# A change to a kernel

A Trainium2 kernel in raw Bass. Each change is traced through the code before it is run; then its result is given, and at the end why.

## The inputs

From the reference program:

~~~python
kernel_name = 'mk_adaln_ffn_d2_seqx_r4_f29fa9'
~~~

The reference program's inputs, by name, type and shape:

~~~text
x: float32 [8, 256, 1024]
condB_thresholds: float32 [8]
condB_deltas: float32 [8]
condB_zeropoints: float32 [8]
itok_B_0_2: int32 [8]
L0_ffn_router_w: float32 [4, 1024]
L0_ffn_A: float32 [4, 16, 1024]
L0_ffn_B: float32 [4, 1024, 16]
L1_cond_W: float32 [1024, 1024]
L1_cond_lora_A: float32 [5, 1024, 32]
L1_cond_lora_B_w: float32 [1024, 32]
L1_ffn_gate: float32 [8, 16]
L1_ffn_kernel: float32 [1024, 1024]
L1_ffn_bias: float32 [1024]
L1_ffn_lora_A: float32 [16, 32, 1024]
L1_ffn_lora_B: float32 [16, 1024, 32]
L1_ffn_lora_A_shared: float32 [32, 1024]
L1_ffn_lora_B_shared: float32 [1024, 32]
~~~

## The kernel

This version passes the check below. Parts that the changes do not touch are left out, as marked.

~~~python
import numpy as np
import concourse.bass as bass
from concourse import mybir
F32 = mybir.dt.float32
F32R = mybir.dt.float32r
I16 = mybir.dt.int16
I32 = mybir.dt.int32
U8 = mybir.dt.uint8
ALU = mybir.AluOpType
ACT = mybir.ActivationFunctionType
AX = mybir.AxisListType.X
P = 128
BATCH = 8
TOK = 256
TT = TOK // P
D = 1024
KT = D // P
G = 8
E, R0 = 4, 16
ER = E * R0
RT = ER + E
R = 32
NL = 16
RG = P // NL
NG = R // RG
LAB = 5
HALF = D // 2
HALVES = 2
STEPS = HALVES * KT
BG = P // R
# ... lines 31 to 33 left out
LORA1 = 0.5
def build(nc, a, out_t, itok):
    arena = [(nc.sbuf_base + 31) // 32 * 32]
    def place(name, shape, dt, at=None, after=0):
        size = int(np.prod(shape[1:])) * mybir.dt.size(dt)
        size = (size + 31) // 32 * 32
        if at is None:
            at = arena[0]
            arena[0] += size
        t = nc.alloc_sbuf_tensor_at(name, shape, dt, offset=at + after)
        return t[:], at
    p_hi, _ = place("p_hi", [P, HALVES, KT, HALF], F32R)
    p_lo, p_lo_at = place("p_lo", [P, HALVES, KT, HALF], F32R)
    p_hi_at = p_lo_at - HALVES * KT * HALF * 4
    half_bytes = KT * HALF * 4
    val, _ = place("val", [P, 3, KT, TOK], F32)
    absx, _ = place("absx", [P, KT, TOK], F32)
    level, _ = place("level", [P, 2, KT, TOK], I16)
    inside, _ = place("inside", [P, 2, KT, TOK], U8)
    xq, _ = place("xq", [P, 2, KT, TOK], F32)
    xbuf, xbuf_at = place("xbuf", [P, 2, KT, TOK], F32)
    x1_hi, x1_at = place("x1_hi", [P, 2, KT, TOK], F32R)
    x1_lo, x1_lo_at = place("x1_lo", [P, 2, KT, TOK], F32R)
    ub, ub_at = place("ub", [P, 2, KT, 2 * R], F32)
    tb, tb_at = place("tb", [2 * R, 2, D], F32)
    uall, _ = place("uall", [P, BATCH, KT, R], F32)
    ra, _ = place("ra", [P, KT, RT], F32)
# ... lines 61 to 68 stand in the diff
    inv, _ = place("inv", [P, G], F32)
    shift, _ = place("shift", [P, G], F32)
    unshift, _ = place("unshift", [P, G], F32)
    width, _ = place("width", [P, G], F32)
    before, _ = place("before", [P, TT, E, E], F32)
    lg, _ = place("lg", [P, TT, E], F32)
    beats, _ = place("beats", [P, TT, E, E], F32)
    ties, _ = place("ties", [P, TT, E, E], F32)
    rank, _ = place("rank", [P, TT, E], F32)
    best, _ = place("best", [P, TT], F32)
    gap, _ = place("gap", [P, TT, E], F32)
    expo, _ = place("expo", [P, TT, E], F32)
    gates, _ = place("gates", [P, TT, E], F32)
    total, _ = place("total", [P, TT], F32)
    idle, _ = place("idle", [P, 1], F32)
    itok_sb, _ = place("itok_sb", [1, BATCH], I32)
# ... lines 85 to 100 stand in the diff
    bdmask, _ = place("bdmask", [P, P], F32, mgt_at)
# ... lines 102 to 111 stand in the diff
    ub_in = [sem("ub_in0"), sem("ub_in1")]
# ... lines 113 to 118 stand in the diff
    vfull, v_made = sem("vfull"), sem("v_made")
    t_made = sem("t_made")
    kfull, k_sum, kp_hi_made, kp_lo_made = sem("kfull"), sem("k_sum"), sem("kp_hi_made"), sem("kp_lo_made")
    w_hi_made, w_lo_made = sem("w_hi_made"), sem("w_lo_made")
    ufull, u_made = sem("ufull"), sem("u_made")
    ofull, p_hi_made, ofree = sem("ofull"), sem("p_hi_made"), sem("ofree")
    abs_made, levels_made, raised = sem("abs_made"), sem("levels_made"), sem("raised")
    valued, masked, merged, q_made = sem("valued"), sem("masked"), sem("merged"), sem("q_made")
    mid_made, gate_step, gap_made, exp_made = sem("mid_made"), sem("gate_step"), sem("gap_made"), sem("exp_made")
    mg_made, mgt_full, mgt_made = sem("mg_made"), sem("mgt_full"), sem("mgt_made")
    dfull, x1_made, x1_hi_made, x1_lo_made = sem("dfull"), sem("x1_made"), sem("x1_hi_made"), sem("x1_lo_made")
    gate_scaled = sem("gate_scaled")
# ... lines 131 to 137 stand in the diff
        return acc(c) if g == 0 else 2 if g % 2 else 1 - acc(c)
    def of_batch(t, u, ahead):
        return 2 * t + u + ahead, (u + ahead) % 2, t + (u + ahead) // 2
    x_v = a["xt"].rearrange("(k p) t -> p k t", p=P)
    out_v = out_t.rearrange("(k p) t -> p k t", p=P)
    w_v = a["w"].rearrange("(o p) (i c) -> i p o c", p=P, c=P)
    k_v = a["k"].rearrange("(o p) (h c) -> h p o c", p=P, c=HALF)
    with nc.allow_non_contiguous_dma(reason="rows of 1 KB and small constants"), nc.Block() as block:
        @block.gpsimd
        def _(pool):
            for c in range(2):
                pool.dma_start(xq[:, c], x_v[:, :, c * TOK:(c + 1) * TOK]).then_inc(xq_in[c], 16)
            with pool.Fori(0, RINGS // 2) as t:
                for u in range(2):
                    c, s, k = of_batch(t, u, 2)
                    pool.wait_ge(levels_made, (c - 1) * G)
# ... lines 154 to 169 stand in the diff
                sp.dma_start(alt[b % BG * R:(b % BG + 1) * R, b // BG],
                             a["alt"][bass.ds(row, 1)].rearrange("o r i -> (o r) i")).then_inc(alt_in, 16)
            for g in range(NG):
# ... lines 173 to 178 stand in the diff
                sp.wait_ge(ufull, min(n, KT))
                sp.dma_start(wst, w_v[n % KT]).then_inc(w_in, 16)
                if n == 1:
                    sp.wait_ge(kp_hi_made, KT)
# ... lines 183 to 204 stand in the diff
            with sp.Fori(0, RINGS // 2) as t:
                for u in range(2):
# ... lines 207 to 212 stand in the diff
            for b in range(RINGS, BATCH):
                store(b, b % 2)
            for s in range(2):
                sp.wait_ge(out_stored[s], 16 * BATCH // 2)
        @block.scalar
        def _(act):
            def magnitude(c, s, k):
                act.wait_ge(xq_in[s], 16 * (k + 1))
                if not (isinstance(c, int) and c == 0):
                    act.wait_ge(q_made, c)
                nc.scalar.activation(absx, xq[:, s], ACT.Abs).then_inc(abs_made, 1)
            def levels(c, s, g):
                if g >= 2:
                    act.wait_ge(raised, c * G + g - 1)
                elif not (isinstance(c, int) and c == 0):
                    act.wait_ge(raised, c * G + g - 1)
                nc.scalar.activation(level[:, g % 2], xq[:, s], ACT.Copy, scale=inv[:, g:g + 1]).then_inc(levels_made, 1)
            def raise_levels(c, s, g):
                act.wait_ge(levels_made, c * G + g + 1)
                first = isinstance(c, int) and c == 0
                if g == 2 and not first:
                    act.wait_ge(mid_made, c)
                elif g >= 3:
                    act.wait_ge(merged, c * (G - 1) + g - 2)
                elif g == 1 and not first:
                    act.wait_ge(merged, c * (G - 1))
                elif g == 0 and not first:
                    act.wait_ge(merged, c * (G - 1) - 1)
# ... lines 241 to 249 stand in the diff
            def weight_hi(n):
# ... lines 251 to 262 stand in the diff
            def v_rows(h):
# ... lines 264 to 311 stand in the diff
            def gated_out(c):
                act.wait_ge(mgt_full, c + 1)
# ... lines 314 to 347 stand in the diff
            batch(RINGS // 2, 0, False, True)
            batch(RINGS // 2, 1, False, False)
        @block.vector
        def _(dve):
            def value(c, s, g):
                dve.wait_ge(raised, c * G + g + 1)
                v = val[:, turn(s, g)]
                nc.vector.tensor_scalar(v, v, width[:, g:g + 1], unshift[:, g:g + 1], ALU.min, ALU.add).then_inc(valued, 1)
# ... lines 356 to 359 left out
            def before_merge(c, g):
                dve.wait_ge(valued, c * G + g + 1)
                dve.wait_ge(masked, c * (G - 1) + g)
                if g >= 2:
                    dve.wait_ge(merged, c * (G - 1) + g - 1)
            def merge(s, g):
                nc.vector.copy_predicated(val[:, acc(s)], inside[:, g % 2], val[:, turn(s, g)]).then_inc(merged, 1)
            def finish(c, s):
                dve.wait_ge(merged, (c + 1) * (G - 1))
                nc.vector.scalar_tensor_tensor(val[:, acc(s)], absx, thr[:, G - 1:G], val[:, acc(s)],
                                               ALU.is_gt, ALU.mult).then_inc(q_made, 1)
            def quant(c, s, g):
                value(c, s, g)
                if g:
                    before_merge(c, g)
                if g + 1 < G:
                    mask(c, g + 1)
                else:
                    nc.vector.memset(idle, 0.0)
                if g:
                    merge(s, g)
                if g + 1 == G:
                    finish(c, s)
            def weight_lo(n):
# ... lines 384 to 390 stand in the diff
                    nc.vector.tensor_tensor(kst[:, o], sbank[o % 2], kst[:, o], ALU.add).then_inc(k_sum, 1)
            def kp_lo_part(h):
                for o in range(KT):
                    dve.wait_ge(kp_hi_made, h * KT + o + 1)
                    nc.vector.tensor_tensor(kp_lo[:, o], kst[:, o], kp_hi[:, o].bitcast(F32), ALU.subtract).then_inc(kp_lo_made, 1)
            dve.wait_ge(consts_in, 16 * N_CONST)
            nc.vector.tensor_tensor(gmix, gate_rep.unsqueeze(2).to_broadcast([P, BATCH, RG]),
                                    gsel.unsqueeze(1).to_broadcast([P, BATCH, RG]), ALU.mult).then_inc(gmix_made, 1)
            nc.vector.max(thr, par[:, 0])
            nc.vector.reciprocal(inv, par[:, 1])
            nc.vector.tensor_scalar(width, par[:, 1], LEVELS, None, ALU.mult)
# ... lines 402 to 429 stand in the diff
                def then(ins):
                    done[0] += 1
                    ins.then_inc(gate_step, 1)
                    dve.wait_ge(gate_step, c * GATE_STEPS + done[0])
                mid = midbank[:, 0:TT * RT].rearrange("p (t m) -> p t m", t=TT)
                dve.wait_ge(mid_made, c + 1)
                then(nc.vector.tensor_copy(lg, mid[:, :, ER:RT]))
                then(nc.vector.reduce_max(best, lg, AX))
                nc.vector.tensor_tensor(gap, lg, best.unsqueeze(2).to_broadcast([P, TT, E]), ALU.subtract).then_inc(gap_made, 1)
                mine = lg.unsqueeze(3).to_broadcast([P, TT, E, E])
                other = lg.unsqueeze(2).to_broadcast([P, TT, E, E])
                then(nc.vector.tensor_tensor(ties, other, mine, ALU.is_equal))
                then(nc.vector.tensor_tensor(ties, ties, before, ALU.mult))
                then(nc.vector.tensor_tensor(beats, other, mine, ALU.is_gt))
                then(nc.vector.tensor_tensor(beats, beats, ties, ALU.add))
                then(nc.vector.reduce_sum(rank, beats, AX))
                dve.wait_ge(exp_made, c + 1)
                then(nc.vector.scalar_tensor_tensor(gates, rank, TOP_K, expo, ALU.is_lt, ALU.mult))
                then(nc.vector.reduce_sum(total, gates, AX))
                then(nc.vector.reciprocal(total, total))
                nc.vector.scalar_tensor_tensor(gates, gates, LORA0, total.unsqueeze(2).to_broadcast([P, TT, E]),
                                               ALU.mult, ALU.mult).then_inc(gate_scaled, 1)
                dve.wait_ge(gate_scaled, c + 1)
                nc.vector.tensor_tensor(mg.rearrange("p t (e r) -> p t e r", e=E), mid[:, :, 0:ER].rearrange("p t (e r) -> p t e r", e=E),
                                        gates.unsqueeze(3).to_broadcast([P, TT, E, R0]), ALU.mult).then_inc(mg_made, 1)
            def x1_sum(c, s, k, p):
                dve.wait_ge(dfull, c * PAIRS + p + 1)
                if p == 0:
                    dve.wait_ge(xbuf_in[s], 16 * (k + 1))
                pair = xbuf[:, s, 2 * p:2 * p + 2].rearrange("p k t -> p (k t)")
                nc.vector.tensor_tensor(pair, sbank[p % 2], pair, ALU.add).then_inc(x1_made, 1)
            def x1_part(c, s, p):
# ... lines 462 to 522 stand in the diff
                       start=True, stop=True).then_inc(kfull, 1)
            def v_product(h):
                pe.wait_ge(k_sum, (h + 1) * KT)
                if h == 0:
                    pe.wait_ge(cbd_made, 1)
                else:
                    pe.wait_ge(v_made, 1)
# ... lines 530 to 537 stand in the diff
                    pe.wait_ge(mg_made, c)
                for t in range(TT):
                    for k in range(KT):
                        last = mm(midbank[:, t * RT:(t + 1) * RT], val[:, acc(s), k, t * P:(t + 1) * P], ra[:, k],
                                  start=k == 0, stop=k == KT - 1)
                last.then_inc(mid_made, 1)
            def gated_turn(c):
                pe.wait_ge(mg_made, c + 1)
# ... lines 546 to 552 stand in the diff
                if not (isinstance(c, int) and c == 0 and p < 2):
                    pe.wait_ge(x1_made, c * PAIRS + p - 1)
                for k in (2 * p, 2 * p + 1):
                    last = mm(sbank[p % 2][:, k % 2 * TOK:(k % 2 + 1) * TOK], ber[:, k * P:(k + 1) * P], mgt, start=True, stop=True)
                last.then_inc(dfull, 1)
            pe.wait_ge(alt_in, 16 * BATCH)
            for n in range(STEPS):
                h, i = divmod(n, KT)
# ... lines 561 to 567 stand in the diff
                        mm(sbank[i % 2][:, 0:BATCH * R], wst[:, o], aefft[:, o], start=o == 0, stop=False)
                    for q in range(BATCH // BG):
                        last = mm(sbank[i % 2][:, q * P:(q + 1) * P], alt[:, q, i * P:(i + 1) * P], cbd[:, q],
                                  start=False, stop=q == BATCH // BG - 1)
                    last.then_inc(ufull, 1)
# ... lines 573 to 596 stand in the diff
                pe.wait_ge(x1_made, (b + 1) * PAIRS)
                pe.wait_ge(ub_in[s], 32 * (sk + 1))
                for k in range(KT):
                    last = mm(zbank[0:2 * R, 0:TOK], ub[:, s, k], xbuf[:, s, k], start=k == 0, stop=k == KT - 1)
                last.then_inc(zfull, 1)
                if follows:
                    mid(n, ns)
# ... lines 604 to 618 stand in the diff
                        if 2 <= j < 2 + PAIRS:
                            layer0(n, j - 2)
            with pe.Fori(0, RINGS // 2) as t:
                for u in range(2):
                    batch(t, u, True)
            batch(RINGS // 2, 0, True)
            batch(RINGS // 2, 1, False)
def kernel(**inputs):
# ... lines 627 to 631 left out
    before = np.broadcast_to((i4[None, :] < i4[:, None]).astype(np.float32), (P, TT, E, E))
    arrays = {
        "xt": c(v["x"].reshape(BATCH * TOK, D).T),
        "par": c(np.broadcast_to(np.stack([v["condB_thresholds"], v["condB_deltas"], v["condB_zeropoints"]]), (P, 3, G))),
        "ra": c(np.concatenate([v["L0_ffn_A"].reshape(ER, D), v["L0_ffn_router_w"]]).reshape(RT, KT, P).transpose(2, 1, 0)),
        "ber": c(v["L0_ffn_B"].transpose(0, 2, 1).reshape(ER, D)),
# ... lines 638 to 640 left out
        "bst": c(v["L1_ffn_lora_B_shared"].T),
        "la": c(v["L1_ffn_lora_A"].transpose(1, 0, 2).reshape(NG, P, D).transpose(1, 0, 2)),
        "lb": c(v["L1_ffn_lora_B"].transpose(2, 0, 1).reshape(NG, P, D).transpose(1, 0, 2)),
        "gate_rep": c(np.tile(v["L1_ffn_gate"].T, (RG, 1))),
        "bw": c(np.tile(v["L1_cond_lora_B_w"].reshape(KT, P, R).transpose(1, 0, 2), (1, 1, BG))),
        "al": c(v["L1_cond_lora_A"].reshape(LAB, KT, P, R).transpose(0, 2, 1, 3)),
        "alt": c(v["L1_cond_lora_A"].transpose(0, 2, 1)),
        "bias": c(v["L1_ffn_bias"].reshape(KT, P).T),
        "gsel": (i16[:, None] // NL == np.arange(RG)[None, :]).astype(np.float32),
        "bdmask": (i16[:, None] // R == i16[None, :] // R).astype(np.float32),
        "ident": np.eye(P, dtype=np.float32),
        "before": c(before),
        "itok": c(v["itok_B_0_2"].reshape(1, BATCH)),
# ... lines 654 to 656 left out
    out_t = nc.dram_tensor("out_t", (D, BATCH * TOK), F32, kind="ExternalOutput").ap()
    itok = aps.pop("itok")
    build(nc, aps, out_t, itok)
    r = run_bass_kernel_spmd(nc, [{f"{k}_in": x for k, x in arrays.items()}], core_ids=[0])
    return c(r.results[0]["out_t"].T).reshape(BATCH, TOK, D)
~~~

## The check

Each version is built for the chip and then run in the instruction-level simulator with its race detector on. The run must end, and the outputs must be finite and agree with the reference within bounds. A version can fail by a data race, a semaphore race, a deadlock, NaN or inf, wrong values, a read of memory that it has not written, or a refusal by the build. The simulator fills memory that was never written with NaN and refuses most reads of bytes that still belong to an earlier tile. The race detector takes semaphore waits and drains, with what follows from them, as order. Queue order serves between TensorE's matmuls and transposes, except in the row-tile case below; on another engine it does not order a compute instruction's write after an earlier compute instruction's read, whatever the distance. It also counts as data races, when nothing orders them, two engines on one PSUM bank and 32-partition quadrant, reads included; two matmuls from different row tiles of one tiling mode into one bank and quadrant; and two Pool instructions in which different Q7 cores both read or both write the same 16 partitions, the cores being counted from each operand's start partition. A wait on an engine's compute instruction covers its earlier compute instructions. Most reads of SBUF or PSUM bytes last written under another tensor's name are refused, padding included.

## Change 1, to the kernel above

~~~diff
--- before.py
+++ after.py
@@ -61,8 +61,8 @@
     ber, _ = place("ber", [ER, D], F32)
     mg, _ = place("mg", [P, TT, ER], F32)
     mgt, mgt_at = place("mgt", [ER, TOK], F32)
-    zt, _ = place("zt", [2 * R, TOK], F32)
-    ident, _ = place("ident", [P, P], F32)
+    zt, zt_at = place("zt", [2 * R, TOK], F32)
+    ident, _ = place("ident", [P, P], F32R)
     bias, _ = place("bias", [P, KT], F32)
     par, _ = place("par", [P, 3, G], F32)
     thr, _ = place("thr", [P, G], F32)
@@ -85,16 +85,18 @@
     gate_rep, _ = place("gate_rep", [P, BATCH], F32)
     gsel, _ = place("gsel", [P, RG], F32)
     gmix, _ = place("gmix", [P, BATCH, RG], F32)
-    kp_hi, _ = place("kp_hi", [P, KT, HALF], F32R, xbuf_at)
-    la, _ = place("la", [P, NG, D], F32, xbuf_at)
-    kp_lo, _ = place("kp_lo", [P, KT, HALF], F32R, x1_at)
-    lb, _ = place("lb", [P, NG, D], F32, x1_at)
-    w_hi, _ = place("w_hi", [P, 2, KT, P], F32R, x1_lo_at)
-    w_lo, _ = place("w_lo", [P, 2, KT, P], F32R, x1_lo_at, 2 * KT * P * 4)
-    wst, _ = place("wst", [P, KT, P], F32, ub_at)
+    la, _ = place("la", [P, NG, D], F32, p_hi_at)
+    lb, _ = place("lb", [P, NG, D], F32, p_lo_at)
     kst, _ = place("kst", [P, KT, HALF], F32, p_hi_at, half_bytes)
     aefft, _ = place("aefft", [P, KT, BATCH * R], F32, p_lo_at, half_bytes)
     alt, _ = place("alt", [P, BATCH // BG, D], F32, p_lo_at, half_bytes + KT * BATCH * R * 4)
+    kp_hi, _ = place("kp_hi", [P, KT, HALF], F32R, x1_at)
+    kp_lo, _ = place("kp_lo", [P, KT, HALF], F32R, x1_lo_at)
+    w_bytes = KT * P * 4
+    w_hi = [place(f"w_hi{i}", [P, KT, P], F32R, xbuf_at, 2 * i * w_bytes)[0] for i in range(2)]
+    w_lo = [place(f"w_lo{i}", [P, KT, P], F32R, xbuf_at, (2 * i + 1) * w_bytes)[0] for i in range(2)]
+    wst, _ = place("wst", [P, KT, P], F32, ub_at)
+    ident_raw, _ = place("ident_raw", [P, P], F32, zt_at)
     tst, _ = place("tst", [P, 2, D], F32, tb_at)
     bw, _ = place("bw", [P, KT, P], F32)
     cbd, _ = place("cbd", [P, BATCH // BG, P], F32)
@@ -102,10 +104,13 @@
     assert arena[0] <= nc.sbuf_usable_end, (arena[0], nc.sbuf_usable_end)
     t_dram = nc.dram_tensor("t_dram", (BATCH, 2 * R, D), F32).ap()
     bank = [nc.alloc_psum_tensor(f"bank{i}", [P, HALF], F32)[:] for i in range(8)]
-    obank, sbank = bank[0:2], bank[2:4]
-    zbank, midbank, mgbank, misc = bank[4], bank[5], bank[6], bank[7]
+    obank, sbank = bank[0:4], bank[4:6]
+    zbank, midbank = bank[6], bank[7]
+    misc = zbank
+    mgbank = midbank[:, HALF // 2:HALF]
     sem = nc.alloc_semaphore
-    consts_in, lora_in, shared_in, itok_in, alt_in = (sem(n) for n in ("consts_in", "lora_in", "shared_in", "itok_in", "alt_in"))
+    consts_in, lora_in, lb_in, shared_in, itok_in, alt_in, ra_in = (
+        sem(n) for n in ("consts_in", "lora_in", "lb_in", "shared_in", "itok_in", "alt_in", "ra_in"))
     xq_in = [sem("xq_in0"), sem("xq_in1")]
     k_in, w_in = sem("k_in"), sem("w_in")
     xbuf_in = [sem("xbuf_in0"), sem("xbuf_in1")]
@@ -113,6 +118,7 @@
     tb_in = [sem("tb_in0"), sem("tb_in1")]
     t_stored, v_stored = [sem("t_stored0"), sem("t_stored1")], sem("v_stored")
     out_stored = [sem("out_stored0"), sem("out_stored1")]
+    ident_made = sem("ident_made")
     tables, table_step, gmix_made = sem("tables"), sem("table_step"), sem("gmix_made")
     sfull, sfree = sem("sfull"), sem("sfree")
     cfull, cbd_made = sem("cfull"), sem("cbd_made")
@@ -131,7 +137,14 @@
     zfull, zt_made = sem("zfull"), sem("zt_made")
     PAIRS = KT // 2
     RINGS = BATCH - 2
-    N_CONST = 12
+    RING = len(obank)
+    N_CONST = 7
+    AHEAD = [(0, 0), (0, 1)]
+    TAKEN = [1, 2, 1, 2, 1, 1, 1, 1, 1, 0, 1, 0, 1, 1, 0, 0]
+    MID0 = 5
+    order = [(c, g) for c in range(2) for g in range(G)][len(AHEAD):]
+    GROUPS = [[order.pop(0) for _ in range(m)] for m in TAKEN]
+    assert not order
     def acc(c):
         return c % 2
     def turn(c, g):
@@ -154,16 +167,19 @@
                     pool.dma_start(xq[:, s], x_v[:, :, bass.ds(c * TOK, TOK)]).then_inc(xq_in[s], 16)
         @block.sync
         def _(sp):
-            for dst, name in ((par, "par"), (gate_rep, "gate_rep"), (gsel, "gsel"), (bdmask, "bdmask"), (ident, "ident"), (before, "before"),
-                              (ra, "ra"), (bias, "bias"), (bw, "bw"), (ber, "ber")):
+            for dst, name in ((par, "par"), (gate_rep, "gate_rep"), (gsel, "gsel"), (bdmask, "bdmask"), (ident_raw, "ident"),
+                              (before, "before"), (bias, "bias")):
                 sp.dma_start(dst, a[name]).then_inc(consts_in, 16)
-            sp.dma_start(tst[2 * R:3 * R, 0], a["as"]).then_inc(consts_in, 16)
-            sp.dma_start(tst[2 * R:3 * R, 1], a["bst"]).then_inc(consts_in, 16)
+            sp.dma_start(la, a["la"]).then_inc(lora_in, 16)
+            sp.dma_start(tst[2 * R:3 * R, 0], a["as"]).then_inc(shared_in, 16)
+            sp.dma_start(tst[2 * R:3 * R, 1], a["bst"]).then_inc(shared_in, 16)
+            sp.dma_start(kst, k_v[0]).then_inc(k_in, 16)
+            sp.dma_start(bw, a["bw"]).then_inc(shared_in, 16)
             sp.dma_start(itok_sb, itok).then_inc(itok_in, 16)
-            sp.dma_start(la, a["la"]).then_inc(lora_in, 16)
-            sp.dma_start(kst, k_v[0]).then_inc(k_in, 16)
-            sp.dma_start(lb, a["lb"]).then_inc(lora_in, 16)
             sp.dma_start(wst, w_v[0]).then_inc(w_in, 16)
+            sp.dma_start(lb, a["lb"]).then_inc(lb_in, 16)
+            sp.dma_start(ra, a["ra"]).then_inc(ra_in, 16)
+            sp.dma_start(ber, a["ber"]).then_inc(ra_in, 16)
             sp.wait_ge(itok_in, 16)
             for b in range(BATCH):
                 row = sp.value_load(itok_sb[0:1, b:b + 1], min_val=0, max_val=LAB - 1)
@@ -173,6 +189,12 @@
                 sp.wait_ge(t_made, 2 * (g + 1))
                 for b in range(BATCH):
                     sp.dma_start(t_dram[b, g * RG:(g + 1) * RG], tst[b * RG:(b + 1) * RG, g % 2]).then_inc(t_stored[g % 2], 16)
+            def adapters(b, s):
+                sp.dma_start(ub[:, s, :, 0:R], uall[:, bass.ds(b, 1)].rearrange("p o k r -> p (o k) r")).then_inc(ub_in[s], 16)
+                row = sp.value_load(itok_sb[0:1, bass.ds(b, 1)], min_val=0, max_val=LAB - 1)
+                sp.dma_start(ub[:, s, :, R:2 * R], a["al"][bass.ds(row, 1)].rearrange("o p k r -> p (o k) r")).then_inc(ub_in[s], 16)
+            def rows(b, s):
+                sp.dma_start(tb[:, s], t_dram[bass.ds(b, 1)].rearrange("o r d -> (o r) d")).then_inc(tb_in[s], 16)
             for n in range(1, STEPS):
                 sp.wait_ge(w_hi_made, n)
                 sp.wait_ge(w_lo_made, n)
@@ -183,22 +205,24 @@
                     sp.wait_ge(kp_lo_made, KT)
                     sp.wait_ge(vfull, 1)
                     sp.dma_start(kst, k_v[1]).then_inc(k_in, 16)
-            sp.wait_ge(v_made, HALVES)
-            for b in range(BATCH):
-                sp.dma_start(t_dram[b, R:2 * R], tst[3 * R:4 * R, 0]).then_inc(v_stored, 16)
-            for s in range(2):
-                sp.wait_ge(t_stored[s], 16 * BATCH * NG // 2)
-            sp.wait_ge(v_stored, 16 * BATCH)
-            sp.wait_ge(ofull, STEPS)
-            def adapters(b, s):
-                sp.dma_start(ub[:, s, :, 0:R], uall[:, bass.ds(b, 1)].rearrange("p o k r -> p (o k) r")).then_inc(ub_in[s], 16)
-                row = sp.value_load(itok_sb[0:1, bass.ds(b, 1)], min_val=0, max_val=LAB - 1)
-                sp.dma_start(ub[:, s, :, R:2 * R], a["al"][bass.ds(row, 1)].rearrange("o p k r -> p (o k) r")).then_inc(ub_in[s], 16)
-                sp.dma_start(tb[:, s], t_dram[bass.ds(b, 1)].rearrange("o r d -> (o r) d")).then_inc(tb_in[s], 16)
+                if n == KT + 1:
+                    sp.wait_ge(v_made, HALVES)
+                    for b in range(BATCH):
+                        sp.dma_start(t_dram[b, R:2 * R], tst[3 * R:4 * R, 0]).then_inc(v_stored, 16)
+                if n == KT + 2:
+                    for s in range(2):
+                        sp.wait_ge(t_stored[s], 16 * BATCH * NG // 2)
+                    sp.wait_ge(v_stored, 16 * BATCH)
+                    for b in range(2):
+                        rows(b, b)
+            sp.wait_ge(w_hi_made, STEPS)
+            sp.wait_ge(w_lo_made, STEPS)
             sp.wait_ge(u_made, KT)
             for b in range(2):
+                adapters(b, b)
+            for b in range(2):
+                sp.wait_ge(ofull, STEPS - 1 + b)
                 sp.dma_start(xbuf[:, b], x_v[:, :, b * TOK:(b + 1) * TOK]).then_inc(xbuf_in[b], 16)
-                adapters(b, b)
             def store(b, s):
                 sp.wait_ge(ofree, STEPS + (b + 1) * KT)
                 sp.dma_start(out_v[:, :, bass.ds(b * TOK, TOK)], xbuf[:, s]).then_inc(out_stored[s], 16)
@@ -207,6 +231,7 @@
                     b, s, k = of_batch(t, u, 0)
                     sp.wait_ge(ofull, STEPS + (b + 1) * KT)
                     adapters(b + 2, s)
+                    rows(b + 2, s)
                     store(b, s)
                     sp.wait_ge(out_stored[s], 16 * (k + 1))
                     sp.dma_start(xbuf[:, s], x_v[:, :, bass.ds((b + 2) * TOK, TOK)]).then_inc(xbuf_in[s], 16)
@@ -241,9 +266,6 @@
                 nc.scalar.activation(val[:, turn(s, g)], level[:, g % 2], ACT.Relu, bias=shift[:, g:g + 1],
                                      scale=par[:, 1, g:g + 1]).then_inc(raised, 1)
             def quant(c, s, k, g):
-                if g == 0:
-                    magnitude(c, s, k)
-                    levels(c, s, 0)
                 if g + 1 < G:
                     levels(c, s, g + 1)
                 raise_levels(c, s, g)
@@ -251,12 +273,10 @@
                 act.wait_ge(w_in, 16 * (n + 1))
                 if n >= 2:
                     act.wait_ge(ofull, n - 1)
-                nc.scalar.activation(w_hi[:, n % 2], wst, ACT.Copy).then_inc(w_hi_made, 1)
+                nc.scalar.activation(w_hi[n % 2], wst, ACT.Copy).then_inc(w_hi_made, 1)
             def kp_split(h):
                 for o in range(KT):
                     act.wait_ge(k_sum, h * KT + o + 1)
-                    if h == 0 and o == 0:
-                        act.wait_ge(sfull, KT + NG * HALVES)
                     if h == 1 and o == 0:
                         act.wait_ge(ofull, KT)
                     nc.scalar.activation(kp_hi[:, o], kst[:, o], ACT.Copy).then_inc(kp_hi_made, 1)
@@ -264,48 +284,6 @@
                 act.wait_ge(vfull, h + 1)
                 nc.scalar.activation(tst[3 * R:4 * R, 0, h * HALF:(h + 1) * HALF], misc[3 * R:4 * R], ACT.Copy,
                                      scale=LORA1).then_inc(v_made, 1)
-            act.wait_ge(tables, 1)
-            magnitude(0, 0, 0)
-            levels(0, 0, 0)
-            for o in range(KT):
-                act.wait_ge(sfull, o + 1)
-                nc.scalar.activation(aefft[:, o].rearrange("p (b g r) -> p b g r", b=BATCH, g=NG),
-                                     sbank[o % 2][:, 0:BATCH * R].rearrange("p (g b r) -> p b g r", g=NG, b=BATCH),
-                                     ACT.Copy).then_inc(sfree, 1)
-            for n in range(NG * HALVES):
-                g, h = divmod(n, HALVES)
-                act.wait_ge(sfull, KT + n + 1)
-                if g >= 2 and h == 0:
-                    act.wait_ge(t_stored[g % 2], 16 * BATCH * (g // 2))
-                nc.scalar.activation(tst[0:2 * R, g % 2, h * HALF:(h + 1) * HALF], sbank[n % 2][0:2 * R],
-                                     ACT.Copy).then_inc(t_made, 1)
-            kp_split(0)
-            weight_hi(0)
-            v_rows(0)
-            for n in range(STEPS):
-                h, i = divmod(n, KT)
-                if not (n == 0):
-                    quant(h, h, 0, i) if i else None
-                else:
-                    levels(0, 0, 1)
-                    raise_levels(0, 0, 0)
-                if n == KT:
-                    magnitude(1, 1, 0)
-                    levels(1, 1, 0)
-                    levels(1, 1, 1)
-                    raise_levels(1, 1, 0)
-                if h == 0:
-                    act.wait_ge(ufull, i + 1)
-                    nc.scalar.activation(uall[:, :, i], sbank[i % 2][:, 0:BATCH * R].rearrange("p (b r) -> p b r", b=BATCH),
-                                         ACT.Copy).then_inc(u_made, 1)
-                if n + 1 < STEPS and n + 1 != KT:
-                    weight_hi(n + 1)
-                act.wait_ge(ofull, n + 1)
-                nc.scalar.activation(p_hi[:, h, i], obank[n % 2], ACT.Copy).then_inc(p_hi_made, 1)
-                if n == KT - 1:
-                    weight_hi(KT)
-                    kp_split(1)
-                    v_rows(1)
             def gate_exp(c):
                 act.wait_ge(gap_made, c + 1)
                 nc.scalar.activation(expo, gap, ACT.Exp).then_inc(exp_made, 1)
@@ -314,34 +292,92 @@
                 if not (isinstance(c, int) and c == 0):
                     act.wait_ge(dfull, c * PAIRS)
                 nc.scalar.activation(mgt, mgbank[0:ER, 0:TOK], ACT.Copy).then_inc(mgt_made, 1)
+            def prologue_quant(c, g):
+                if g == 0:
+                    act.wait_ge(xq_in[c], 16)
+                    levels(c, c, 0)
+                quant(c, c, 0, g)
+                if g == 0 and c:
+                    magnitude(c, c, 0)
+            act.wait_ge(tables, 1)
+            nc.scalar.activation(ident, ident_raw, ACT.Copy).then_inc(ident_made, 1)
+            magnitude(0, 0, 0)
+            for o in range(KT):
+                act.wait_ge(sfull, o + 1)
+                nc.scalar.activation(aefft[:, o].rearrange("p (b g r) -> p b g r", b=BATCH, g=NG),
+                                     sbank[o % 2][:, 0:BATCH * R].rearrange("p (g b r) -> p b g r", g=NG, b=BATCH),
+                                     ACT.Copy).then_inc(sfree, 1)
+                if o == KT // 2:
+                    prologue_quant(*AHEAD[0])
+            prologue_quant(*AHEAD[1])
+            kp_split(0)
+            weight_hi(0)
+            for n in range(NG * HALVES):
+                g, h = divmod(n, HALVES)
+                act.wait_ge(sfull, KT + n + 1)
+                if g >= 2 and h == 0:
+                    act.wait_ge(t_stored[g % 2], 16 * BATCH * (g // 2))
+                nc.scalar.activation(tst[0:2 * R, g % 2, h * HALF:(h + 1) * HALF], sbank[n % 2][0:2 * R],
+                                     ACT.Copy).then_inc(t_made, 1)
+            v_rows(0)
+            for c, g in GROUPS[0]:
+                prologue_quant(c, g)
+            for n in range(STEPS):
+                h, i = divmod(n, KT)
+                for c, g in GROUPS[n + 1] if n + 1 < STEPS else []:
+                    prologue_quant(c, g)
+                if h == 0:
+                    act.wait_ge(ufull, i + 1)
+                    nc.scalar.activation(uall[:, :, i], sbank[i % 2][:, 0:BATCH * R].rearrange("p (b r) -> p b r", b=BATCH),
+                                         ACT.Copy).then_inc(u_made, 1)
+                if n + 1 < STEPS:
+                    weight_hi(n + 1)
+                if n == KT + 1:
+                    gate_exp(0)
+                if n == KT + 3:
+                    gated_out(0)
+                act.wait_ge(ofull, n + 1)
+                nc.scalar.activation(p_hi[:, h, i], obank[n % RING], ACT.Copy).then_inc(p_hi_made, 1)
+                if n == KT - 1:
+                    kp_split(1)
+                    v_rows(1)
             def x1_part(c, s, p):
                 act.wait_ge(x1_made, c * PAIRS + p + 1)
                 if not (isinstance(c, int) and c < 2):
                     act.wait_ge(ofull, STEPS + (c - 1) * KT)
                 nc.scalar.activation(x1_hi[:, s, 2 * p:2 * p + 2], xbuf[:, s, 2 * p:2 * p + 2], ACT.Copy).then_inc(x1_hi_made, 1)
-            gate_exp(0)
-            gated_out(0)
-            for p in range(PAIRS):
-                x1_part(0, 0, p)
+            TAKES = [[], [0], [1, 2], [3], [4, 5], [6], [7], []]
             def batch(t, u, quants, follows):
                 b, s, _ = of_batch(t, u, 0)
                 n, ns, _ = of_batch(t, u, 1)
                 c, cs, ck = of_batch(t, u, 2)
+                if quants:
+                    act.wait_ge(xq_in[cs], 16 * (ck + 1))
+                    levels(c, cs, 0)
+                    quant(c, cs, ck, 0)
                 for j in range(KT):
                     if j == 0:
                         act.wait_ge(zfull, b + 1)
                         if not (isinstance(b, int) and b == 0):
                             act.wait_ge(ofull, STEPS + b * KT)
                         nc.scalar.activation(zt, zbank[0:2 * R, 0:TOK], ACT.Copy).then_inc(zt_made, 1)
-                    if quants:
-                        quant(c, cs, ck, j)
+                        if quants:
+                            magnitude(c, cs, ck)
+                        if follows:
+                            gate_exp(n)
+                    if quants and j + 1 < G:
+                        quant(c, cs, ck, j + 1)
                     if follows:
-                        if j == 1:
-                            gate_exp(n)
                         if j == 2:
                             gated_out(n)
                         if 3 <= j < 3 + PAIRS:
                             x1_part(n, ns, j - 3)
+                    for m in TAKES[j]:
+                        act.wait_ge(ofull, STEPS + b * KT + m + 1)
+                        nc.scalar.activation(xbuf[:, s, m], obank[m % RING][:, 0:TOK], ACT.Identity,
+                                             bias=bias[:, m:m + 1]).then_inc(ofree, 1)
+            for p in range(PAIRS):
+                x1_part(0, 0, p)
             with act.Fori(0, RINGS // 2) as t:
                 for u in range(2):
                     batch(t, u, True, True)
@@ -384,7 +420,7 @@
                 dve.wait_ge(w_hi_made, n + 1)
                 if n >= 2:
                     dve.wait_ge(ofull, n - 1)
-                nc.vector.tensor_tensor(w_lo[:, n % 2], wst, w_hi[:, n % 2].bitcast(F32), ALU.subtract).then_inc(w_lo_made, 1)
+                nc.vector.tensor_tensor(w_lo[n % 2], wst, w_hi[n % 2].bitcast(F32), ALU.subtract).then_inc(w_lo_made, 1)
             def k_add(h):
                 for o in range(KT):
                     dve.wait_ge(kfull, h * KT + o + 1)
@@ -402,28 +438,6 @@
             nc.vector.tensor_tensor(shift, par[:, 1], par[:, 2], ALU.mult).then_inc(table_step, 1)
             dve.wait_ge(table_step, 1)
             nc.vector.tensor_scalar(unshift, shift, -1.0, None, ALU.mult).then_inc(tables, 1)
-            dve.wait_ge(cfull, 1)
-            for q in range(BATCH // BG):
-                last = nc.vector.scalar_tensor_tensor(cbd[:, q], misc[:, q * P:(q + 1) * P], LORA1, bdmask, ALU.mult, ALU.mult)
-            last.then_inc(cbd_made, 1)
-            dve.wait_ge(k_in, 16)
-            k_add(0)
-            kp_lo_part(0)
-            weight_lo(0)
-            dve.wait_ge(tables, 1)
-            for n in range(STEPS):
-                h, i = divmod(n, KT)
-                quant(h, h, i)
-                if n + 1 < STEPS and n + 1 != KT:
-                    weight_lo(n + 1)
-                if n == KT - 1:
-                    dve.wait_ge(k_in, 32)
-                    k_add(1)
-                dve.wait_ge(p_hi_made, n + 1)
-                nc.vector.tensor_tensor(p_lo[:, h, i], obank[n % 2], p_hi[:, h, i].bitcast(F32), ALU.subtract).then_inc(ofree, 1)
-                if n == KT - 1:
-                    weight_lo(KT)
-                    kp_lo_part(1)
             GATE_STEPS = 10
             def gate(c):
                 done = [0]
@@ -462,61 +476,70 @@
                 dve.wait_ge(x1_hi_made, c * PAIRS + p + 1)
                 nc.vector.tensor_tensor(x1_lo[:, s, 2 * p:2 * p + 2], xbuf[:, s, 2 * p:2 * p + 2],
                                         x1_hi[:, s, 2 * p:2 * p + 2].bitcast(F32), ALU.subtract).then_inc(x1_lo_made, 1)
-            gate(0)
+            for c, g in AHEAD:
+                quant(c, c, g)
+            dve.wait_ge(k_in, 16)
+            k_add(0)
+            kp_lo_part(0)
+            weight_lo(0)
+            dve.wait_ge(cfull, 1)
+            for q in range(BATCH // BG):
+                last = nc.vector.scalar_tensor_tensor(cbd[:, q], misc[:, q * P:(q + 1) * P], LORA1, bdmask, ALU.mult, ALU.mult)
+            last.then_inc(cbd_made, 1)
+            for n in range(STEPS):
+                h, i = divmod(n, KT)
+                if n == KT - 1:
+                    dve.wait_ge(k_in, 32)
+                    k_add(1)
+                for c, g in GROUPS[n]:
+                    quant(c, c, g)
+                if n == KT + 1:
+                    gate(0)
+                if n + 1 < STEPS and n + 1 != KT:
+                    weight_lo(n + 1)
+                dve.wait_ge(p_hi_made, n + 1)
+                nc.vector.tensor_tensor(p_lo[:, h, i], obank[n % RING], p_hi[:, h, i].bitcast(F32), ALU.subtract).then_inc(ofree, 1)
+                if n == KT - 1:
+                    weight_lo(KT)
+                    kp_lo_part(1)
             for p in range(PAIRS):
                 x1_sum(0, 0, 0, p)
                 x1_part(0, 0, p)
             def batch(t, u, quants, follows):
-                b, s, _ = of_batch(t, u, 0)
                 n, ns, nk = of_batch(t, u, 1)
                 c, cs, _ = of_batch(t, u, 2)
                 for j in range(KT):
+                    if follows:
+                        if 3 <= j < 3 + PAIRS:
+                            x1_sum(n, ns, nk, j - 3)
+                        if 4 <= j < 4 + PAIRS:
+                            x1_part(n, ns, j - 4)
                     if quants:
                         quant(c, cs, j)
-                    if follows:
-                        if j == 0:
-                            gate(n)
-                        if 4 <= j < 4 + PAIRS:
-                            x1_part(n, ns, j - 4)
-                        if 3 <= j < 3 + PAIRS:
-                            x1_sum(n, ns, nk, j - 3)
-                    dve.wait_ge(ofull, STEPS + b * KT + j + 1)
-                    nc.vector.scalar_tensor_tensor(xbuf[:, s, j], obank[j % 2][:, 0:TOK], bias[:, j:j + 1], xbuf[:, s, j],
-                                                   ALU.add, ALU.add).then_inc(ofree, 1)
+                    if follows and j == 0:
+                        gate(n)
             with dve.Fori(0, RINGS // 2) as t:
                 for u in range(2):
                     batch(t, u, True, True)
             batch(RINGS // 2, 0, False, True)
-            batch(RINGS // 2, 1, False, False)
         @block.tensor
         def _(pe):
             mm = nc.tensor.matmul
             gm = gmix.rearrange("p b r -> p (b r)")
             pe.wait_ge(gmix_made, 1)
-            pe.wait_ge(lora_in, 32)
+            pe.wait_ge(lora_in, 16)
             for o in range(KT):
                 if o >= 2:
                     pe.wait_ge(sfree, o - 1)
                 for g in range(NG):
                     last = mm(sbank[o % 2][:, g * BATCH * RG:(g + 1) * BATCH * RG], la[:, g, o * P:(o + 1) * P], gm, start=True, stop=True)
                 last.then_inc(sfull, 1)
-            for n in range(NG * HALVES):
-                g, h = divmod(n, HALVES)
-                if n < 2:
-                    pe.wait_ge(sfree, KT - 1 + n)
-                else:
-                    pe.wait_ge(t_made, n - 1)
-                mm(sbank[n % 2][0:2 * R], gm, lb[:, g, h * HALF:(h + 1) * HALF], start=True, stop=True).then_inc(sfull, 1)
-            pe.wait_ge(sfree, KT)
-            for o in range(KT):
-                last = mm(misc[:, 0:BATCH * R], bw[:, o], aefft[:, o], start=o == 0, stop=o == KT - 1)
-            last.then_inc(cfull, 1)
             def k_update(h):
                 for o in range(KT):
                     if o >= 2:
                         pe.wait_ge(k_sum, h * KT + o - 1)
                     elif h == 0:
-                        pe.wait_ge(t_made, NG * HALVES - 1 + o)
+                        pe.wait_ge(sfree, KT - 1 + o)
                     else:
                         pe.wait_ge(u_made, KT - 1 + o)
                     mm(sbank[o % 2], tst[2 * R:3 * R, 0, o * P:(o + 1) * P], tst[2 * R:3 * R, 1, h * HALF:(h + 1) * HALF],
@@ -530,8 +553,22 @@
                 for o in range(KT):
                     last = mm(misc, bw[:, o], kst[:, o], start=o == 0, stop=o == KT - 1)
                 last.then_inc(vfull, 1)
+            pe.wait_ge(shared_in, 48)
             k_update(0)
+            pe.wait_ge(sfree, KT)
+            for o in range(KT):
+                last = mm(misc[:, 0:BATCH * R], bw[:, o], aefft[:, o], start=o == 0, stop=o == KT - 1)
+            last.then_inc(cfull, 1)
+            pe.wait_ge(lb_in, 16)
+            for n in range(NG * HALVES):
+                g, h = divmod(n, HALVES)
+                if n < 2:
+                    pe.wait_ge(k_sum, KT - 1 + n)
+                else:
+                    pe.wait_ge(t_made, n - 1)
+                mm(sbank[n % 2][0:2 * R], gm, lb[:, g, h * HALF:(h + 1) * HALF], start=True, stop=True).then_inc(sfull, 1)
             v_product(0)
+            pe.wait_ge(ra_in, 32)
             def mid(c, s):
                 pe.wait_ge(q_made, c + 1)
                 if not (isinstance(c, int) and c == 0):
@@ -546,7 +583,7 @@
                 if not (isinstance(c, int) and c == 0):
                     pe.wait_ge(mgt_made, c)
                 for t in range(TT):
-                    last = mm(mgbank[0:ER, t * P:(t + 1) * P], mg[:, t], ident, start=True, stop=True)
+                    last = mm(mgbank[0:ER, t * P:(t + 1) * P], mg[:, t], ident.bitcast(F32), start=True, stop=True)
                 last.then_inc(mgt_full, 1)
             def layer0(c, p):
                 pe.wait_ge(mgt_made, c + 1)
@@ -561,7 +598,7 @@
                 if h == 0:
                     pe.wait_ge(w_in, 16 * (n + 1))
                     if i < 2:
-                        pe.wait_ge(k_sum, KT - 1 + i)
+                        pe.wait_ge(t_made, NG * HALVES - 1 + i)
                     else:
                         pe.wait_ge(u_made, i - 1)
                     for o in range(KT):
@@ -573,24 +610,24 @@
                 if n == KT - 1:
                     k_update(1)
                 pe.wait_ge(w_lo_made, n + 1)
-                if n >= 2:
-                    pe.wait_ge(ofree, n - 1)
+                if n >= RING:
+                    pe.wait_ge(ofree, n - RING + 1)
                 for o in range(KT):
                     if i == 0:
                         pe.wait_ge(kp_lo_made, h * KT + o + 1)
-                    mm(obank[n % 2], w_hi[:, n % 2, o], kp_hi[:, o], start=o == 0, stop=False)
-                    mm(obank[n % 2], w_hi[:, n % 2, o], kp_lo[:, o], start=False, stop=False)
-                    last = mm(obank[n % 2], w_lo[:, n % 2, o], kp_hi[:, o], start=False, stop=o == KT - 1)
+                    mm(obank[n % RING], w_hi[n % 2][:, o], kp_hi[:, o], start=o == 0, stop=False)
+                    mm(obank[n % RING], w_hi[n % 2][:, o], kp_lo[:, o], start=False, stop=False)
+                    last = mm(obank[n % RING], w_lo[n % 2][:, o], kp_hi[:, o], start=False, stop=o == KT - 1)
                 last.then_inc(ofull, 1)
                 if n == KT - 1:
                     v_product(1)
-                if n == KT:
+                if n == MID0:
                     mid(0, 0)
-            gated_turn(0)
+                if n == KT + 2:
+                    pe.wait_ge(ident_made, 1)
+                    gated_turn(0)
             for p in range(PAIRS):
                 layer0(0, p)
-            def low_rank(b, s, j):
-                mm(obank[j % 2][:, 0:TOK], tb[:, s, j * P:(j + 1) * P], zt, start=False, stop=True).then_inc(ofull, 1)
             def batch(t, u, follows):
                 b, s, sk = of_batch(t, u, 0)
                 n, ns, _ = of_batch(t, u, 1)
@@ -604,15 +641,18 @@
                 pe.wait_ge(x1_lo_made, (b + 1) * PAIRS)
                 for j in range(KT):
                     h, at = j // (KT // 2), j % (KT // 2) * P
-                    pe.wait_ge(ofree, STEPS + b * KT + j - 1)
+                    pe.wait_ge(ofree, STEPS + b * KT + j - RING + 1)
+                    o = obank[j % RING][:, 0:TOK]
                     for k in range(KT):
-                        mm(obank[j % 2][:, 0:TOK], p_hi[:, h, k, at:at + P], x1_hi[:, s, k], start=k == 0, stop=False)
-                        mm(obank[j % 2][:, 0:TOK], p_hi[:, h, k, at:at + P], x1_lo[:, s, k], start=False, stop=False)
-                        mm(obank[j % 2][:, 0:TOK], p_lo[:, h, k, at:at + P], x1_hi[:, s, k], start=False, stop=False)
+                        mm(o, p_hi[:, h, k, at:at + P], x1_hi[:, s, k], start=k == 0, stop=False)
+                        mm(o, p_hi[:, h, k, at:at + P], x1_lo[:, s, k], start=False, stop=False)
+                        mm(o, p_lo[:, h, k, at:at + P], x1_hi[:, s, k], start=False, stop=False)
+                    mm(o, ident, x1_hi[:, s, j], start=False, stop=False)
+                    mm(o, ident, x1_lo[:, s, j], start=False, stop=False)
                     if j == 0:
                         pe.wait_ge(zt_made, b + 1)
                         pe.wait_ge(tb_in[s], 16 * (sk + 1))
-                    low_rank(b, s, j)
+                    mm(o, tb[:, s, j * P:(j + 1) * P], zt, start=False, stop=True).then_inc(ofull, 1)
                     if follows:
                         if j == 1:
                             gated_turn(n)
~~~

### Trace

1. The hunks in order.
 - ident becomes F32R; zt's address is kept.
 - Staging is re-placed: la on p_hi half 0, lb on p_lo half 0, kst and aefft/alt as before, kp_hi on x1_hi, kp_lo on x1_lo, w_hi/w_lo as lists on xbuf, ident_raw on zt.
 - PSUM: obank is banks 0-3, sbank 4-5, zbank = misc = bank 6, midbank = bank 7 with mgbank as its columns 256-511.
 - New semaphores lb_in, ra_in, ident_made; N_CONST is 7; AHEAD/TAKEN/GROUPS schedule the prologue quantisation.
 - Sync: loads reordered, rows() split from adapters(), v and t stores moved into the step loop.
 - Scalar: prologue reordered, TAKES evacuates obank with Identity and bias.
 - Vector: prologue reordered, the output add removed, the last batch removed.
 - TensorE: k_update earlier, ring of 4, ident matmuls add x1 into the output, gate turn in the prologue.

2. Counts. The consts list holds par, gate_rep, gsel, bdmask, ident_raw, before, bias: 7, matching N_CONST. shared_in gets as, bst, bw = 48, matching `pe.wait_ge(shared_in, 48)`. ra_in gets 32. TAKEN sums 1+2+1+2+1+1+1+1 = 10, then 1+0+1+0+1+1+0+0 = 4: 14 = 16-2, so `assert not order` holds. After AHEAD the order is (0,2)..(0,7),(1,0)..(1,7). GROUPS: 0:(0,2); 1:(0,3),(0,4); 2:(0,5); 3:(0,6),(0,7); 4:(1,0); 5:(1,1); 6:(1,2); 7:(1,3); 8:(1,4); 10:(1,5); 12:(1,6); 13:(1,7).

3. Space. kp_hi takes 8*512*4 = 16384 bytes, and x1_hi per partition is 2*8*256*4 = 16384; kp_lo likewise fits x1_lo. The four w tiles are 4096 each, exactly xbuf's 16384. la is NG*1024*4 = 4*4096 = 16384, one half of p_hi. ident_raw is 512 bytes in zt's 1024. No arena name was added, so space does not grow.

4. Does p_hi overwrite la while it is read? p_hi[:,0,0] is written after ofull 1, hence after all TensorE LoRA products. p_lo half 0 overwrites lb; lb products precede step 0 on the same queue. Half 1 of p_hi overlies kst, written from n=8 on: p_hi[:,1,0] needs ofull 9, whose products need kp_lo_made up to 16 (`pe.wait_ge(kp_lo_made, h * KT + o + 1)`), kst's last vector reader, and v_product(1), which is issued at n=7 before step 8. p_lo half 1 overlies aefft and alt, read only in h=0 steps. All closed.

5. w lists: w_hi[n%2] is rewritten after `act.wait_ge(ofull, n - 1)`, which covers step n-2. w_lo reads w_hi behind w_hi_made. Is w_hi[n%2] overwritten while the vector subtract of n-2 reads it? ofull n-1 follows w_lo_made n-1. xbuf load b=0 waits ofull STEPS-1, i.e. step 14: buffer 0 (even steps, bytes 0-8191) is exactly xbuf[:,0]. b=1 waits STEPS, buffer 1. The sync queue already waits w_hi_made and w_lo_made STEPS. A neat split, closed. x1_hi 0 over kp_hi: x1_part(0) needs x1_made, hence dfull, which follows step 15 on TensorE. kp_hi's vector readers precede kp_lo_made, itself awaited by TensorE. Closed.

6. ub over wst: adapters after w_hi_made and w_lo_made STEPS and u_made KT. wst is read by the aefft products through ufull 8, before u_made 8. tb over tst: rows(b) at n=10 waits t_stored, v_stored. tst rows 64-95 (as, bst) are read by k_update(1), but tb has only 64 partitions, rows 0-63. t_stored covers those rows' readers. v_made 2 at n=9: v_rows(1) is scalar work after p_hi_made 8 at n=7. Sync at n=9 has already waited w_hi_made 9, ufull. Does scalar weight_hi(8) come before kp_split(1)? Yes, in `n + 1 < STEPS` at n=7; it needs w_in 9, loaded after w_hi_made 8 and w_lo_made 8. w_lo(7) is issued by vector at n=6. kst's second half, at n==1, waits kp_hi_made 8, kp_lo_made 8, vfull 1. No cycle.

7. Scalar-versus-vector quant order. Scalar: prologue_quant(0,0) does levels 0,1 and raise 0; (0,1) does levels 2, which waits raised 1, then raise 1 waits levels_made. Scalar runs before o=5; vector quant(0,0) needs consts and raised 1, mask(0,1) needs abs_made 1. For (0,2) raise waits only levels. (1,0): levels(1,1,0) waits raised 7+... = 8+0-1 = 7, a buffer reuse; mask readers of level are on vector, in the lines left out. levels(1,1,1) waits raised 8. raise(1,0) waits merged 6, its turn slot is a non-accumulator. raise(1,1) waits merged 7, and vector makes merge 7 in quant(0,7), GROUPS[3]; raise(1,1) is in GROUPS[5], issued by scalar at n=4. Vector GROUPS[3] precedes p_lo at n=3; its needs are met. raise(1,2) waits mid_made 1: GROUPS[6], issued by scalar at n=5 before `act.wait_ge(ofull, 6)` and p_hi of step 5. TensorE issues mid(0,0) after step 5's ofull (MID0=5). Step 5 needs ufull 6 (banks freed by u_made 4), w_hi(5), w_lo(5): scalar issued weight_hi(5) at n=4, vector weight_lo(5) at n=4. It needs ofree 2. Also n=5 ufull 6 itself needs nothing later. Mid then needs q_made 1, from vector GROUPS[3]. So scalar is freed, no deadlock.

8. magnitude(1): in prologue_quant(1,0) after quant, waits q_made 1; vector's finish in GROUPS[3] precedes. absx is read by finish(0). Good. In the loop, magnitude(c) waits q_made c after quant 0, and finish c-1 belongs to an earlier iteration. Finish(c) must read the new absx: does vector wait abs_made? No printed line of finish waits it, but its merged wait follows raised of g=7, which scalar issues after magnitude, and a wait covers earlier scalar instructions. Closed.

9. PSUM banks. misc = zbank = bank 6: cfull output is read by vector (cbd) and then v_product(0) writes bank 6 rows 0-127; it waits cbd_made 1 for h=0. k_sum wait 8 too. v_product(1) waits v_made 1. zbank batch 0 waits, in TensorE order, dfull/x1 work long after v_made 2? v_rows(1) reads bank 6 before scalar's gated_out(0), whose mgt_made layer0 awaits. Closed. Bank 7: mid writes columns 0-135, mgbank 256-511. mid(n) against scalar reading mgbank for gated_out: gated_turn(n) writes bank 7 while vector's gate reads mid? It waits mg_made n+1, the last mid read. mid(n+1) waits mg_made, but must also follow scalar's read of mgbank for n: layer0(n) waits mgt_made n+1 on TensorE earlier in the queue. For mid(1) in batch 0, layer0(0) precedes. Closed.
 Gate(0) at vector n=9, gate_exp(0) scalar n=9, gated_turn TensorE n=10 after step 10, gated_out scalar n=11 after weight_hi(12). Vector gate needs exp_made, from scalar after weight_hi(10); that waits w_in 11, from w_lo_made 10, weight_lo(9) done at n=8. But vector weight_lo(10) follows gate(0), no loop. Sync at n=9 and 10 also waits v_made and stores; scalar v_rows(1) is done.

10. sbank: k_update(0) o<2 waits sfree 7+o; lb products wait k_sum 7+n; aefft products wait t_made 7+i; k_update(1) u_made 7+i; layer0(0) p<2 has no x1_made wait in c==0. Closed.

11. The LoRA ring: kp_split(0) on scalar precedes T rows; TensorE lb products wait k_sum only, so scalar's k_sum wait does not depend on them. v_product(0) waits cbd_made; vector reaches cbd after weight_lo(0), which needs w_hi_made 1. Good. But vector first runs AHEAD quant: (0,1) needs raised 2, in prologue_quant(0,1), scalar after sfree 8, independent of vector beyond tables. Closed.

12. Main loop. Residual is now x1_hi+x1_lo via ident in fp32r with identity exactly 1; x1_hi and x1_lo rounded carry x. TAKES covers 0..7; matmul j waits ofree 16+8b+j-3. For j=3, that needs take 0, at scalar j=1. Scalar at j=2 waits gated_out(n), mgt_full, gated_turn at TensorE j=1. Scalar j=3 x1_part p=0 needs dfull, `layer0(n, j - 2)` at TensorE j=2. TAKES[3]=[3] comes after x1_part 0. TensorE j=5 waits ofree for m=2 (TAKES[2]); dfull p=3 at j=5, scalar j=6 before take 6. Take 7 at scalar j=6 is before j=7; fine. TensorE j=6 needs take 3, at scalar j=3 after x1_made for p=0. Vector j=3 does x1_sum p=0 before quant 3, no cycle; it needs dfull after TensorE j=2.

13. xbuf[:,s] writing by TAKES: zbank products read xbuf for b before zfull, then ofull; vector x1_lo subtract is awaited by x1_lo_made. Next x load follows out_stored, and store waits ofree. The x1 write at n for s'=ns is different. x1_hi/x1_lo for n wait ofull STEPS+(c-1)*KT on scalar, and vector follows x1_hi_made. Reuse of x1_hi by n=2 needs batch 0's ofull, KT·1: closed.

14. Operand mix: each accumulation already mixes F32R with the F32 tb/zt product, and mg with ident.bitcast(F32) pairs fp32 with fp32. ident is written by an activation as F32R, so it is rounded by a producer. ident_raw under zt is read only by scalar, and zt's writer is the same engine but a different name; does queue order cover write-after-read there? TensorE waits ident_made before gated_turn(0), and zt is written after zfull 1, later on TensorE, so the read is ordered. zt's matmul readers see bytes written under zt, all 1024 bytes.

15. Forecast: the riskiest new accesses are the xbuf loads over the w tiles, closed by `sp.wait_ge(ofull, STEPS - 1 + b)`, and the zt write over ident_raw, closed through ident_made. The mask lines left out keep some doubt, but no printed line fails. A pass is expected.

Verdict before the run: it passes the check (chance of passing: 75 in 100).

### Result

The version passed the check.

## Why change 1 passed

A near version failed with a data race:

~~~text
RaceCondition: Single-core race (core 0)
READ(xq_55) without proper synchronization with prior op WRITE(xq_55) that updates xq_in1 to 16, but this READ only waited on xq_in1 >= 0. The prior op is SDMA packets on SWDGE queue 0 (qPoolDynamic) engines 0,1,2,3,4,5,6,7,8,9,10,11,12,13,14,15 (#1 on engine 0).
Prior Instruction I-111 :  PL DMACopy out=[dt.float32@xq_55_set+2048:[[4096, 128], [256, 8], [1, 256]]] in=[dt.float32@xt_in_set+256:[[2048, 128], [262144, 8], [1, 256]]] queue=qPoolDynamic mode=Copy oob_is_err=True cce_op=AluOpType.bypass single_packet=False ant_dge_precooked=False  update:S[xq_in1]+=16
[cut]
~~~

From that version to this one:

~~~diff
--- before.py
+++ after.py
@@ -295,4 +295,5 @@
             def prologue_quant(c, g):
                 if g == 0:
+                    act.wait_ge(xq_in[c], 16)
                     levels(c, c, 0)
                 quant(c, c, 0, g)
~~~

The weak point is the first scalar read of `xq[:, 1]`. The removed prologue ran `magnitude(1, 1, 0)` before `levels(1, 1, 0)`, so `act.wait_ge(xq_in[s], 16 * (k + 1))` inside `magnitude` protected both. The change moves that call behind the quantisation: in `prologue_quant`, `if g == 0 and c:` runs `magnitude` only after `levels(c, c, 0)` and `quant`. `levels` waits on `raised`, never on `xq_in`. The added `act.wait_ge(xq_in[c], 16)` therefore carries the order for c = 1. For c = 0 the earlier `magnitude(0, 0, 0)` already waits.

The near version lacks exactly that line. Its message names the Pool DMA I-111 writing `xq_55` from `xt_in_set+256`, batch 1's columns, and a read that "only waited on xq_in1 >= 0". The message as printed does not identify the reading instruction; likely it is the `ACT.Copy` of `levels(1, 1, 0)`.

The message decides the case, and the Trainium skill's DMA page agrees: only the full increment of 16 means that all the data has landed. The main loop was reordered the same way, and `act.wait_ge(xq_in[cs], 16 * (ck + 1))` before `levels(c, cs, 0)` guards it; a version without that one was not run.

On a chip. No chip run of this version is shown, and a pass in the simulator leaves that open.

The trace in hindsight. The forecast was right. Steps 4 to 6 soundly close the staging overlays, but no step asks what orders the early read of `xq[:, 1]`; steps 7 and 8 pass by it.

False: step 1, "v and t stores moved": the v stores did move, but the t stores stay where they were and only their `t_stored` waits moved. Step 4, aefft "read only in h=0 steps": the `cfull` product reads it earlier. Step 7, raise(1,0)'s "turn slot is a non-accumulator": `turn(1, 0)` is `acc(1)` = 1. Step 11, lb products "wait k_sum only": all wait `lb_in`, and from n = 2 on they wait `t_made` instead of `k_sum`; the conclusion stands, as `k_update(0)` precedes them on TensorE. Step 12, "For j=3, that needs take 0": 16+8b needs none of this batch; "j=5 waits ofree for m=2": m=1; "j=6 needs take 3": take 2; "scalar j=6 before take 6": take 6 is at j=5.

Step 15 leaves some doubt to the left-out mask lines; the pass settles that doubt for the simulator.

To carry over. When a change moves the call that held a buffer's DMA wait behind another reader of that buffer, check that the reader now first on that engine has its own wait for the full increment, for each buffer half separately.
